# A change to a kernel

A Trainium2 kernel in raw Bass. Each change is traced through the code before it is run; then its result is given, and at the end why.

## The inputs

From the reference program:

~~~python
kernel_name = 'mk_xattn_ffn_d4_seqx_r4_8193b8'
~~~

The reference program's inputs, by name, type and shape:

~~~text
x: float32 [8, 512, 256]
ctx_1024: float32 [8, 512, 256]
L0_xattn_Wq: float32 [256, 256]
L0_xattn_bq: float32 [256]
L0_xattn_Wk: float32 [256, 256]
L0_xattn_bk: float32 [256]
L0_xattn_Wv: float32 [256, 256]
L0_xattn_bv: float32 [256]
L0_xattn_Wo: float32 [256, 256]
L0_xattn_bo: float32 [256]
L0_ffn_Wq: float32 [256, 256]
L0_ffn_bq: float32 [256]
L0_ffn_Wk: float32 [256, 256]
L0_ffn_bk: float32 [256]
L0_ffn_Wv: float32 [256, 256]
L0_ffn_bv: float32 [256]
L0_ffn_Wp: float32 [256, 256]
L0_ffn_bp: float32 [256]
L0_ffn_Wr: float32 [15, 256]
L0_ffn_br: float32 [15]
L0_ffn_Ws: float32 [2, 256]
L0_ffn_bs: float32 [2]
L0_ffn_temperature: float32 [16, 1, 1]
L0_ffn_query_embedding: float32 [16, 1, 16]
L1_xattn_wq: float32 [256, 256]
L1_xattn_bq: float32 [256]
L1_xattn_wk: float32 [256, 256]
L1_xattn_bk: float32 [256]
L1_xattn_wv: float32 [256, 256]
L1_xattn_bv: float32 [256]
L1_xattn_wo: float32 [256, 256]
L1_xattn_bo: float32 [256]
L1_ffn_w_fc: float32 [1024, 256]
L1_ffn_b_fc: float32 [1024]
L1_ffn_w_proj: float32 [256, 1024]
L1_ffn_b_proj: float32 [256]
L2_xattn_Wq: float32 [256, 256]
L2_xattn_bq: float32 [256]
L2_xattn_Wk: float32 [256, 256]
L2_xattn_bk: float32 [256]
L2_xattn_Wv: float32 [256, 256]
L2_xattn_bv: float32 [256]
L2_xattn_Wp: float32 [256, 256]
L2_xattn_bp: float32 [256]
L2_ffn_W1: float32 [1024, 256]
L2_ffn_b1: float32 [1024]
L2_ffn_W2: float32 [256, 1024]
L2_ffn_b2: float32 [256]
L3_xattn_Wq: float32 [256, 1024]
L3_xattn_Wk: float32 [256, 1024]
L3_xattn_Wv: float32 [256, 1024]
L3_xattn_Wk_ip: float32 [256, 1024]
L3_xattn_Wv_ip: float32 [256, 1024]
L3_xattn_Wk_ap: float32 [256, 1024]
L3_xattn_Wv_ap: float32 [256, 1024]
L3_xattn_Wo: float32 [1024, 256]
L3_xattn_bo: float32 [256]
L3_xattn_rel_k: float32 [33, 64]
L3_xattn_rel_v: float32 [33, 64]
L3_xattn_alpha: float32 []
L3_xattn_beta: float32 []
L3_ffn_Wg: float32 [8, 256, 256]
L3_ffn_Wu: float32 [8, 256, 256]
L3_ffn_Wd: float32 [8, 256, 256]
L3_ffn_Wr: float32 [256, 8]
L3_ffn_temperature: float32 [1]
~~~

## The kernel

This version passes the check below. Parts that the changes do not touch are left out, as marked.

~~~python
from contextlib import ExitStack
import concourse.bass as bass
from concourse import mybir
F32 = mybir.dt.float32
BF16 = mybir.dt.bfloat16
U32 = mybir.dt.uint32
ALU = mybir.AluOpType
ACT = mybir.ActivationFunctionType
AX = mybir.AxisListType
P = 128
SEQS = 8
S = 512
D = 256
TILES = S // P
C = D // P
# ... lines 16 to 33 left out
    def sb(self, name, shape, dt):
        return self.stack.enter_context(self.nc.sbuf_tensor(f"{self.name}_{name}", shape, dt))
    def ps(self, name, shape, dt):
        return self.stack.enter_context(self.nc.psum_tensor(f"{self.name}_{name}", shape, dt))
    def sem(self, name):
        self.sems.append(self.nc.alloc_semaphore(f"{self.name}_{name}"))
        return self.sems[-1]
# ... lines 41 to 44 left out
        self.number, self.parity, self.later = number, number % 2, number > 0
        self.there = 0 <= number < ITEMS
        self.layer, self.seq = number // SEQS, number % SEQS
        self.cross = self.layer != 1
        self.kind = "cross" if self.cross else "mixture"
# ... lines 50 to 56 left out
    def rows(self, x_sb, t, n):
        return x_sb[:, self.seq * TILES + t:self.seq * TILES + t + n, :]
STEPS = 32
def rounds(steps):
    for number in range(-2, ITEMS + 1):
# ... lines 62 to 74 left out
    if what in ("k", "xnT", "q", "qT"):
# ... lines 76 to 78 left out
    if what in ("hT", "gates", "y") or (what, c) == ("raw", 3):
        return -1
    return 0
def softmax_attentions(nc, T, G, name, kind):
# ... lines 83 to 85 left out
    x_sb, ident, identb, own_rows = G["x"], G["ident"], G["identb"], G["own"]
    with Phase(nc, name) as ph:
        shapes = {"wk": [P, C, D], "wq": [P, C, D], "bqk": [P, 2, C], "wv": [P, C, D], "bv": [P, D], "bo": [P, D],
                  "wo": [P, C, D]}
        more = {"bq": [P, D], "qe": [P, C], "temp": [P, C], "wgate": [P, C, 17], "bgate": [P, TILES, 17]}
# ... lines 91 to 94 left out
        stats = ph.sb("stats", [P, TILES, 6], F32)
        wait_spot = ph.sb("wait_spot", [P, 1], F32)
        mv = ph.sb("mv", [P, TILES, 2], F32)
        vareps = ph.sb("vareps", [P, TILES], F32)
        rstd = ph.sb("rstd", [P, TILES], F32)
        xn = ph.sb("xn", [P, TILES, D], F32)
# ... lines 101 to 139 left out
        ps_t = ph.ps("ps_t", [P, S], F32)
        weights_in = {layer: ph.sem(f"{layer}_weights_in") for layer in LAYERS}
# ... lines 142 to 144 left out
        bn_done, stats_ready, vareps_ready, rstd_ready, xn_ready, biased = (
            ph.sem("bn_done"), ph.sem("stats_ready"), ph.sem("vareps_ready"), ph.sem("rstd_ready"),
            ph.sem("xn_ready"), ph.sem("biased"))
        k_step, k_split, q_step, q_split = ph.sem("k_step"), ph.sem("k_split"), ph.sem("q_step"), ph.sem("q_split")
# ... lines 149 to 160 left out
        taken = {w: ph.sem(f"{w}_taken") for w in sorted(kinds)}
# ... lines 162 to 236 left out
                nc.gpsimd.tensor_tensor(vareps[:], mv[:, :, 1], G["eps"][:].broadcast_to([P, TILES]),
                                        ALU.add).then_inc(vareps_ready, 1)
                pool.wait_ge(vareps_ready, q.count(1, 1))
                nc.gpsimd.tensor_tensor(rstd[:], vareps[:], G["neghalf"][:].broadcast_to([P, TILES]),
                                        ALU.pow).then_inc(rstd_ready, 1)
# ... lines 242 to 261 left out
                nc.gpsimd.tensor_tensor(rnorm[:], qlen[:], G["neghalf"][:].broadcast_to([P, TILES * HEADS]),
                                        ALU.pow).then_inc(rnorm_ready, 1)
# ... lines 264 to 316 left out
            def moments(q):
                dve.wait_ge(bn_done, q.count(TILES, TILES))
                V.memset(wait_spot[:], 0.0)
                for t in range(TILES):
                    V.bn_aggr(mv[:, t, :], stats[:, t, :]).then_inc(stats_ready, 1)
            def normalised(q, tiles):
                if tiles[0] == 0:
                    dve.wait_ge(rstd_ready, q.count(1, 1))
                for t in tiles:
                    V.tensor_scalar(xn[:, t, :], q.rows(x_sb, t, 1).rearrange("p a d -> p (a d)"),
                                    mv[:, t, 0:1], rstd[:, t:t + 1], ALU.subtract, ALU.mult).then_inc(xn_ready, 1)
# ... lines 328 to 547 left out
        def _(pe):
# ... lines 549 to 582 left out
            def turned(src, c):
                for t in range(TILES):
                    i = nc.tensor.transpose(ps_t[:, t * P:(t + 1) * P], src[:, t, c * P:(c + 1) * P], ident[:])
                return i
            def projected(w, c, moving):
                for ci in range(C):
                    i = nc.tensor.matmul(ps_t[:], w[:, ci, c * P:(c + 1) * P], moving[:, ci, :],
                                         start=(ci == 0), stop=(ci == C - 1))
                return i
# ... lines 592 to 648 left out
            def steps(q):
# ... lines 650 to 652 left out
                for n in range(STEPS):
                    for k, (mine, w, c) in enumerate(due(q, n)):
                        last = due(q, n)[k - 1] if k else occupant(q, n)
                        if last is not None:
                            theirs, what, part = last
# ... lines 658 to 677 left out
def build(nc, T, phases):
    with ExitStack() as st:
        G = {
            "x": st.enter_context(nc.sbuf_tensor("x_res", [P, SEQS * TILES, D], F32)),
            "ident": st.enter_context(nc.sbuf_tensor("ident", [P, P], F32)),
            "identb": st.enter_context(nc.sbuf_tensor("identb", [P, P], BF16)),
            "own": st.enter_context(nc.sbuf_tensor("own", [P, 4, P], F32)),
            "neghalf": st.enter_context(nc.sbuf_tensor("neghalf", [P, 1], F32)),
            "eps": st.enter_context(nc.sbuf_tensor("eps", [P, 1], F32)),
            "one": st.enter_context(nc.sbuf_tensor("one", [P, 1], F32)),
# ... lines 688 to 692 left out
        with nc.Block() as block:
# ... lines 694 to 699 left out
            def _(dve):
                nc.vector.memset(G["eps"][:], LN_EPS).then_inc(consts, 1)
                nc.vector.memset(G["one"][:], 1.0).then_inc(consts, 1)
                nc.vector.memset(G["neghalf"][:], -0.5).then_inc(consts, 1)
                dve.wait_ge(loaded, 32)
                nc.vector.tensor_copy(G["identb"][:], G["ident"][:]).then_inc(consts, 1)
                dve.wait_ge(consts, 4)
        for f, name, kind in PHASES:
# ... lines 708 to 717 left out
class Norm:
    def __init__(self, ph, turned=F32, width=1):
        self.stats = ph.sb("stats", [P, TILES, 6], F32)
        self.wait_spot = ph.sb("wait_spot", [P, 1], F32)
        self.mv = ph.sb("mv", [P, TILES, 2], F32)
        self.vareps = ph.sb("vareps", [P, TILES], F32)
        self.rstd = ph.sb("rstd", [P, TILES], F32)
        self.xn = ph.sb("xn", [P, TILES, D], F32)
        self.bn_done, self.stats_ready = ph.sem("bn_done"), ph.sem("stats_ready")
        self.ve_ready, self.rstd_ready, self.xn_ready = ph.sem("ve_ready"), ph.sem("rstd_ready"), ph.sem("xn_ready")
    def moments(self, nc, dve, G, seq):
        x_sb = G["x"]
        for t in range(TILES):
            nc.vector.bn_stats(self.stats[:, t, :], x_sb[:, bass.ds(seq * TILES + t, 1), :]
                               .rearrange("p a d -> p (a d)")).then_inc(self.bn_done, 1)
        dve.wait_ge(self.bn_done, seq * TILES + TILES)
        nc.vector.memset(self.wait_spot[:], 0.0)
        for t in range(TILES):
            nc.vector.bn_aggr(self.mv[:, t, :], self.stats[:, t, :]).then_inc(self.stats_ready, 1)
    def normalised(self, nc, dve, G, seq):
        dve.wait_ge(self.rstd_ready, seq + 1)
        for t in range(TILES):
            i = nc.vector.tensor_scalar(self.xn[:, t, :], G["x"][:, bass.ds(seq * TILES + t, 1), :]
                                        .rearrange("p a d -> p (a d)"), self.mv[:, t, 0:1],
                                        self.rstd[:, t:t + 1], ALU.subtract, ALU.mult)
        i.then_inc(self.xn_ready, 1)
    def deviation(self, nc, pool, G, seq):
        pool.wait_ge(self.stats_ready, seq * TILES + TILES)
        nc.gpsimd.tensor_tensor(self.vareps[:], self.mv[:, :, 1], G["eps"][:].broadcast_to([P, TILES]),
                                ALU.add).then_inc(self.ve_ready, 1)
        pool.wait_ge(self.ve_ready, seq + 1)
        nc.gpsimd.tensor_tensor(self.rstd[:], self.vareps[:], G["neghalf"][:].broadcast_to([P, TILES]),
                                ALU.pow).then_inc(self.rstd_ready, 1)
def over_sequences(engine, body):
    with engine.Fori(0, SEQS - 1) as seq:
        body(seq, True)
    body(SEQS - 1, False)
BLOCK = 32
EXPONENT = 0x7F800000
# ... lines 757 to 1041 stand in the diff
    with Phase(nc, name) as ph:
        nm = Norm(ph)
        wq = ph.sb("wq", [P, C, D], F32)
        wkv = ph.sb("wkv", [P, C, 2 * D], F32)
        wo = ph.sb("wo", [P, C, D], F32)
        bqk = ph.sb("bqk", [P, 2, D], F32)
        bv = ph.sb("bv", [P, D], F32)
        bo = ph.sb("bo", [P, D], F32)
        mask = ph.sb("mask", [P, P + H8], F32)
        kv_in = ph.sb("kv_in", [P, C, S], F32)
# ... lines 1052 to 1054 left out
        total = ph.sb("total", [P, 2, TILES * HEADS], F32)
# ... lines 1056 to 1065 left out
        weights_in, kv_free, kv_here = ph.sem("weights_in"), ph.sem("kv_free"), ph.sem("kv_here")
# ... lines 1067 to 1071 left out
        hT_ps, hT_ready, y_ps, x_done, biased = (ph.sem("hT_ps"), ph.sem("hT_ready"), ph.sem("y_ps"),
                                                 ph.sem("x_done"), ph.sem("biased"))
        set_up = ph.sem("set_up")
        W = T[name]
# ... lines 1076 to 1078 left out
        def _(sp):
            for dst, key in ((wq, "wq"), (wkv, "wkv"), (bqk, "bqk"), (bv, "bv"), (wo, "wo"), (bo, "bo"),
                             (mask, "mask")):
                sp.dma_start(dst[:], W[key]).then_inc(weights_in, 16)
# ... lines 1083 to 1087 left out
        def _(pool):
            nm.deviation(nc, pool, G, 0)
            nc.gpsimd.memset(vx[:], 1.0).then_inc(set_up, 1)
            pool.sem_inc(kv_free, 1)
            pool.wait_ge(weights_in, 16 * NW)
            def body(seq, more):
                if more:
                    nm.deviation(nc, pool, G, seq + 1)
                pool.wait_ge(nm.xn_ready, seq + 1)
                xs = x_sb[:, bass.ds(seq * TILES, TILES), :]
                nc.gpsimd.tensor_tensor(xs, xs, bo[:].unsqueeze(1).broadcast_to([P, TILES, D]),
                                        ALU.add).then_inc(biased, 1)
            over_sequences(pool, body)
        @block.vector
        def _(dve):
# ... lines 1103 to 1167 left out
            def body(seq, more):
# ... lines 1169 to 1180 left out
                xs = x_sb[:, bass.ds(seq * TILES, TILES), :]
# ... lines 1182 to 1193 left out
        def _(act):
            def turned(seq):
                act.wait_ge(xnT_ps, seq + 1)
                nc.scalar.copy(xnT[:], ps_c[:]).then_inc(xnT_ready, 1)
# ... lines 1198 to 1203 left out
            def body(seq, more):
                act.wait_ge(qT_ps, seq + 1)
                nc.scalar.copy(qT[:], ps_b[:]).then_inc(qT_ready, 1)
                if more:
                    key_exponentials(seq + 1)
                    turned(seq + 1)
                act.wait_ge(hT_ps, seq + 1)
                nc.scalar.copy(hT[:], ps_c[:]).then_inc(hT_ready, 1)
                if more:
                    query_exponentials(seq + 1)
# ... lines 1214 to 1295 left out
    x_sb, ident = G["x"], G["ident"]
    KH = HID // P
    with Phase(nc, name) as ph:
        nm = Norm(ph)
# ... lines 1300 to 1314 left out
        ps_h = ph.ps("ps_h", [P, 4, 512], F32)
        ps_y = ph.ps("ps_y", [P, 2, 512], F32)
        weights_in, w_step, sum_ps, w_quant = (ph.sem("weights_in"), ph.sem("w_step"), ph.sem("sum_ps"),
                                               ph.sem("w_quant"))
        xnT_ps, xnT_ready, h_ps, h_ready, y_ps = (ph.sem("xnT_ps"), ph.sem("xnT_ready"), ph.sem("h_ps"),
                                                  ph.sem("h_ready"), ph.sem("y_ps"))
        x_done, biased, x_step, x_split = ph.sem("x_done"), ph.sem("biased"), ph.sem("x_step"), ph.sem("x_split")
        high_ready, rest_ready, mid_ready = ph.sem("high_ready"), ph.sem("rest_ready"), ph.sem("mid_ready")
        W = T[name]
# ... lines 1324 to 1401 left out
            def turned(seq):
                act.wait_ge(xnT_ps, seq + 1)
                nc.scalar.copy(xnT[:], ps_x[:]).then_inc(xnT_ready, 1)
            def body(seq, more):
                for f in range(KH):
                    act.wait_ge(h_ps, seq * KH + f + 1)
                    if f >= 4:
                        act.wait_ge(h_ready, seq * KH + f - 3)
                    nc.scalar.activation(hf[:, f % 4], ps_h[:, f % 4], ACT.Relu, bias=b1[:, f:f + 1])
                    nc.scalar.activation(hparts[:, 0, f], ps_h[:, f % 4], ACT.Relu,
                                         bias=b1[:, f:f + 1]).then_inc(high_ready, 1)
                if more:
                    turned(seq + 1)
# ... lines 1415 to 1458 left out
    x_sb, ident = G["x"], G["ident"]
    E = EXPERTS
    with Phase(nc, name) as ph:
        nm = Norm(ph)
# ... lines 1463 to 1467 left out
        earlier = ph.sb("earlier", [P, E, E], F32)
# ... lines 1469 to 1478 left out
        ps_y = ph.ps("ps_y", [P, 2, 512], F32)
        ps_x = ph.ps("ps_x", [P, 2, 512], F32)
        weights_in, set_up = ph.sem("weights_in"), ph.sem("set_up")
        xnT_ps, xnT_ready, r_ps, r_step, r_exp1, r_exp2 = (ph.sem("xnT_ps"), ph.sem("xnT_ready"), ph.sem("r_ps"),
                                                           ph.sem("r_step"), ph.sem("r_exp1"), ph.sem("r_exp2"))
        gu_ps, act_ready, h_ready, y_ps, y_taken = (ph.sem("gu_ps"), ph.sem("act_ready"), ph.sem("h_ready"),
                                                    ph.sem("y_ps"), ph.sem("y_taken"))
        r_exp1s, weights_ready = ph.sem("r_last"), ph.sem("weights_ready")
        experts_in = [ph.sem("first_experts_in"), ph.sem("last_experts_in")]
        W = T[name]
# ... lines 1489 to 1501 left out
            def body(seq, more):
                if more:
                    nm.deviation(nc, pool, G, seq + 1)
# ... lines 1505 to 1574 left out
            def summed(seq, e, tiles):
                for t in tiles:
                    n = TILES * e + t
                    dve.wait_ge(y_ps, seq * E * TILES + n + 1)
                    if e >= 1:
                        dve.wait_ge(y_taken, seq * E * TILES + n - TILES + 1)
                    xt = x_sb[:, bass.ds(seq * TILES + t, 1), :].rearrange("p a d -> p (a d)")
                    V.scalar_tensor_tensor(out=xt, in0=ps_y[:, n % 2, 0:D], scalar=r["weights"][:, t, e:e + 1],
                                           in1=xt, op0=ALU.mult, op1=ALU.add).then_inc(y_taken, 1)
# ... lines 1584 to 1607 left out
            def turned(seq):
                act.wait_ge(xnT_ps, seq + 1)
                nc.scalar.copy(xnT[:], ps_x[:]).then_inc(xnT_ready, 1)
# ... lines 1611 to 1622 left out
            def body(seq, more):
                for n in range(2, 2 * E):
                    silu(seq, n)
                if more:
                    turned(seq + 1)
                    router_exponentials(seq + 1)
                    for n in range(2):
                        act.wait_ge(h_ready, seq * 2 * E + 2 * E + n - 1)
                        silu(seq + 1, n)
# ... lines 1632 to 1713 left out
    def rows(self, x_sb, t, n):
        return x_sb[:, bass.ds(self.count(TILES, t), n), :]
# ... lines 1716 to 1725 left out
    for what, c in FILLS[p]:
# ... lines 1727 to 1753 left out
    for seq in range(SEQS):
# ... lines 1755 to 1757 left out
def streams_attention(nc, T, G, name, kind):
    x_sb, ident = G["x"], G["ident"]
    SCALE = DIMH ** -0.5
    with Phase(nc, name) as ph:
        nm = Norm(ph)
        ahead = G["streams"]
        wq, wo = ahead["wq"], ahead["wo"]
# ... lines 1765 to 1792 left out
        ps = ph.ps("ps", [P, 8, 512], F32)
        SB, TB, OB, PJ = 0, 4, 6, 7
        weights_in, rel_zeroed, tanh_done, set_up = (ph.sem("weights_in"), ph.sem("rel_zeroed"), ph.sem("tanh_done"),
                                                     ph.sem("set_up"))
        kv_here, kvm_zeroed, kvm_ready = ph.sem("kv_here"), ph.sem("kvm_zeroed"), ph.sem("kvm_ready")
        in_bank = {w: ph.sem(f"{w}_ps") for w in (*FILL_PER, "X")}
        taken = {w: ph.sem(f"{w}_taken") for w in (*FILL_PER, "X")}
# ... lines 1800 to 1806 left out
        rs_ready, biased = ph.sem("rs_ready"), ph.sem("biased")
        W = T[name]
# ... lines 1809 to 1984 left out
        def _(act):
# ... lines 1986 to 2010 left out
            def exps(q, n, first):
# ... lines 2012 to 2014 left out
                for e in range(2):
                    for s, (a, b) in enumerate(SEGMENTS):
                        i = nc.scalar.activation(pexp[:, n % 4, e, a:b], ps[:, SB + 2 * (n % 2) + e, a:b], ACT.Exp,
                                                 bias=nmax[:, n % 4, s, e:e + 1], accum_out=sums[:, n % 4, s, e:e + 1])
                i.then_inc(exp_done, 1)
            def turned(q, m, e, first):
                act.wait_ge(pt_ps, q.count(2 * LAST, 2 * m + e + 1))
                if e == 0 and not (first and m < 2):
                    act.wait_ge(pv_done, q.count(LAST, m - 1))
                nc.scalar.copy(pT[:, m % 2, e], ps[:, TB + e]).then_inc(pt_ready, 1)
            def heads_out(q, b, first):
                gd, half = b // 2, b % 2
# ... lines 2027 to 2051 left out
        def _(pe):
# ... lines 2053 to 2107 left out
            def scores(q, n, first):
# ... lines 2109 to 2114 left out
                for e in range(2):
                    half = slice(DIMH * e, DIMH * (e + 1))
                    bank = SB + 2 * (n % 2) + e
# ... lines 2118 to 2151 left out
            def steps(q, g, first, last):
                for p in range(PAIRS):
# ... lines 2154 to 2157 left out
                    for k, (w, c) in enumerate(due):
# ... lines 2159 to 2162 left out
                        turn(q, n - 2, 1, first)
                    if g >= 0 and there(n - 3, first, last):
                        values(q, n - 3, first)
                    for k, (w, c) in enumerate(due):
                        if k > 0:
                            fill(q, g, p, k, w, c, first, last)
            over_groups(steps)
def more_arrays(A, arrays, chunked, columns, rows):
    import numpy as np
    def outer(w):
# ... lines 2173 to 2180 stand in the diff
    arrays["L2x.bqk"] = np.stack([rows(A["L2_xattn_bq"]), rows(A["L2_xattn_bk"])], 1)
    arrays["L2x.bv"] = rows(A["L2_xattn_bv"])
    arrays["L2x.bo"] = rows(A["L2_xattn_bp"])
    eye8 = np.eye(8, dtype=np.float32)
    arrays["L2x.mask"] = np.concatenate([np.kron(eye8, np.ones((16, 16), np.float32)),
                                         np.kron(eye8, np.ones((16, 1), np.float32))], 1)
    arrays["L2f.w1"] = chunked(A["L2_ffn_W1"].T)
    arrays["L2f.w2"] = chunked(A["L2_ffn_W2"].T)
    arrays["L2f.b1"] = columns(A["L2_ffn_b1"])
    arrays["L2f.b2"] = rows(A["L2_ffn_b2"])
    arrays["L3x.wq"] = chunked(A["L3_xattn_Wq"])
    for s, end in enumerate(("", "_ip", "_ap")):
# ... lines 2193 to 2217 left out
def more_scratch(nc, T):
    T["rel_scratch"] = nc.dram_tensor("rel_scratch", (P, GH, SKEW), F32, kind="Internal").ap()
    T["prob_scratch"] = nc.dram_tensor("prob_scratch", (P, GH, SKEW), F32, kind="Internal").ap()
# ... lines 2221 to 2229 left out
def kernel(**inputs):
# ... lines 2231 to 2233 left out
    A = {k: np.asarray(v) for k, v in inputs.items()}
    def chunked(w):
        return np.ascontiguousarray(w.reshape(w.shape[0] // 128, 128, w.shape[1]).transpose(1, 0, 2))
    def columns(b):
        return np.ascontiguousarray(b.reshape(-1, 128).T)
    def rows(b):
        return np.ascontiguousarray(np.broadcast_to(b, (128,) + b.shape))
    arrays = {"x": A["x"], "ctxT": np.ascontiguousarray(
        A["ctx_1024"].transpose(0, 2, 1).reshape(8, 2, 128, 512).transpose(0, 2, 1, 3)),
        "ident": np.eye(128, dtype=np.float32)}
# ... lines 2244 to 2262 left out
    arrays = {k: np.ascontiguousarray(v) for k, v in arrays.items()
              if "." not in k or k.split(".")[0] in ALL_PHASES}
    nc = _bacc.Bacc("TRN2", target_bir_lowering=False, num_devices=1)
    T = {}
# ... lines 2267 to 2272 left out
    T["parts_scratch"] = nc.dram_tensor("parts_scratch", (2, 3, 2, 128, 512), BF16, kind="Internal").ap()
    more_scratch(nc, T)
    T["out"] = nc.dram_tensor("out_x", (8, 512, 256), F32, kind="ExternalOutput").ap()
# ... lines 2276 to 2278 left out
~~~

## The check

Each version is built for the chip and then run in the instruction-level simulator with its race detector on. The run must end, and the outputs must be finite and agree with the reference within bounds. A version can fail by a data race, a semaphore race, a deadlock, NaN or inf, wrong values, a read of memory that it has not written, or a refusal by the build. The simulator fills memory that was never written with NaN and refuses most reads of bytes that still belong to an earlier tile. The race detector takes semaphore waits and drains, with what follows from them, as order. Queue order serves between TensorE's matmuls and transposes, except in the row-tile case below; on another engine it does not order a compute instruction's write after an earlier compute instruction's read, whatever the distance. It also counts as data races, when nothing orders them, two engines on one PSUM bank and 32-partition quadrant, reads included; two matmuls from different row tiles of one tiling mode into one bank and quadrant; and two Pool instructions in which different Q7 cores both read or both write the same 16 partitions, the cores being counted from each operand's start partition. A wait on an engine's compute instruction covers its earlier compute instructions. Most reads of SBUF or PSUM bytes last written under another tensor's name are refused, padding included.

## Change 1, to the kernel above

~~~diff
--- before.py
+++ after.py
@@ -757,285 +757,286 @@
 ROUND = 1.5 * 2.0 ** 20
 TINY = 2.0 ** -126
 HID = 1024
+def bias_rows():
+    return ((0, 32), (32, 64), (64, 96))
 def quantised_ffn(nc, T, G, name, kind):
     x_sb, ident, identb = G["x"], G["ident"], G["identb"]
     FB = HID // BLOCK
-    KB = D // BLOCK
     KH = HID // P
+    UNITS = SEQS * TILES
     with Phase(nc, name) as ph:
-        nm = Norm(ph)
+        stats = ph.sb("stats", [P, TILES, 6], F32)
+        mv = ph.sb("mv", [P, TILES, 2], F32)
+        wait_spot = ph.sb("wait_spot", [P, 1], F32)
+        negone = ph.sb("negone", [P, 1], F32)
+        exponent = ph.sb("exponent", [P, 1], U32)
+        rounding = ph.sb("rounding", [P, 1], F32)
+        vareps = ph.sb("vareps", [P, TILES], F32)
+        negmean = ph.sb("negmean", [P, TILES], F32)
+        rstd = ph.sb("rstd", [P, TILES], F32)
+        shift = ph.sb("shift", [P, TILES], F32)
+        xn = ph.sb("xn", [P, TILES, D], F32)
         wfc = ph.sb("wfc", [P, KH, D], F32)
         wpr = ph.sb("wpr", [P, C, HID], F32)
-        wtmp = ph.sb("wtmp", [P, 2, 2048], F32)
         wfcq = ph.sb("wfcq", [P, KH, D], BF16)
         wprq = ph.sb("wprq", [P, C, HID], BF16)
         wfcT = ph.sb("wfcT", [P, C, HID], BF16)
         wprT = ph.sb("wprT", [P, KH, D], BF16)
-        wmax = ph.sb("wmax", [P, 2, 64], F32)
-        wmag = ph.sb("wmag", [P, 2, 64], F32)
-        bfc = ph.sb("bfc", [1, HID], F32)
-        bfc_rest = ph.sb("bfc_rest", [1, 2, HID], F32)
-        bparts = ph.sb("bparts", [1, 3, HID], BF16)
-        ones_row = ph.sb("ones_row", [1, P], BF16)
-        bpr = ph.sb("bpr", [P, D], F32)
-        xmax = ph.sb("xmax", [P, TILES * KB], F32)
-        xmag = ph.sb("xmag", [P, TILES * KB], F32)
-        xsum = ph.sb("xsum", [P, TILES, D], F32)
+        bias = ph.sb("bias", [96, HID + D], F32)
+        bparts = ph.sb("bparts", [96, HID + D], BF16)
+        three = ph.sb("three", [96, P], BF16)
+        peak = ph.sb("peak", [P, 2, FB], F32)
+        mag = ph.sb("mag", [P, 2, FB], F32)
+        total = ph.sb("total", [P, 2, HID], F32)
         xq = ph.sb("xq", [P, TILES, D], BF16)
-        xqT = ph.sb("xqT", [P, C, S], BF16)
+        xqT = ph.sb("xqT", [P, 2, C, S], BF16)
         hg = ph.sb("hg", [P, 2, HID], F32)
-        hmax = ph.sb("hmax", [P, 2, FB], F32)
-        hmag = ph.sb("hmag", [P, 2, FB], F32)
-        hsum = ph.sb("hsum", [P, 2, HID], F32)
         hq = ph.sb("hq", [P, 2, HID], BF16)
         hqT = ph.sb("hqT", [P, 2, KH, P], BF16)
         ps_h = ph.ps("ps_h", [P, 2, HID], F32)
         ps_t = ph.ps("ps_t", [P, 2, KH, P], BF16)
         ps_y = ph.ps("ps_y", [P, 2, 512], F32)
-        weights_in, w_step, w_quant = ph.sem("weights_in"), ph.sem("w_step"), ph.sem("w_quant")
-        w_ps, w_turned = ph.sem("w_ps"), ph.sem("w_turned")
-        q_step, xq_ready, xqT_ps, xqT_ready = (ph.sem("q_step"), ph.sem("xq_ready"), ph.sem("xqT_ps"),
-                                               ph.sem("xqT_ready"))
-        h_ps, hg_ready, hmag_ready, hsum_ready = (ph.sem("h_ps"), ph.sem("hg_ready"), ph.sem("hmag_ready"),
-                                                  ph.sem("hsum_ready"))
-        h_step, hq_ready, hqT_ps, hqT_ready = (ph.sem("h_step"), ph.sem("hq_ready"), ph.sem("hqT_ps"),
-                                               ph.sem("hqT_ready"))
-        y_ps, x_done, biased = ph.sem("y_ps"), ph.sem("x_done"), ph.sem("biased")
+        wfc_in = [ph.sem(f"wfc{h}_in") for h in range(2)]
+        wpr_in, bias_in = ph.sem("wpr_in"), ph.sem("bias_in")
+        constants, bn_done, stats_ready, rstd_ready, xn_ready = (
+            ph.sem("constants"), ph.sem("bn_done"), ph.sem("stats_ready"), ph.sem("rstd_ready"), ph.sem("xn_ready"))
+        pool_step, bias_high, bias_rest, bias_mid, bias_low = (
+            ph.sem("pool_step"), ph.sem("bias_high"), ph.sem("bias_rest"), ph.sem("bias_mid"), ph.sem("bias_low"))
+        q_step, total_ready, quantised = ph.sem("q_step"), ph.sem("total_ready"), ph.sem("quantised")
+        turn_ps, turn_taken = ph.sem("turn_ps"), ph.sem("turn_taken")
+        h_ps, hg_ready, y_ps, y_taken = ph.sem("h_ps"), ph.sem("hg_ready"), ph.sem("y_ps"), ph.sem("y_taken")
         W = T[name]
         block = ph.stack.enter_context(nc.Block())
         def blocks(a):
             return a.rearrange("p (n b) -> p n b", b=BLOCK)
+        def of_x(seq):
+            return ("x", seq)
+        def of_hidden(u):
+            return ("hidden", u)
+        order = [of_x(0), ("wfc", 0), ("wfc", 1), ("wpr", 0), ("wpr", 1)]
+        for u in range(UNITS):
+            order += [of_hidden(u)] + [of_x(u // TILES + 1)] * (u % TILES == 1 and u // TILES < SEQS - 1)
+        number = {what: n for n, what in enumerate(order)}
         @block.sync
         def _(sp):
-            for dst, key in ((wfc, "wfc"), (wpr, "wpr"), (bfc, "bfc"), (bpr, "bpr")):
-                sp.dma_start(dst[:], W[key]).then_inc(weights_in, 16)
+            for h in range(2):
+                sp.dma_start(wfc[:, 4 * h:4 * h + 4], W["wfc"][:, 4 * h:4 * h + 4]).then_inc(wfc_in[h], 16)
+            sp.dma_start(bias[:], W["bias"]).then_inc(bias_in, 16)
+            sp.dma_start(wpr[:], W["wpr"]).then_inc(wpr_in, 16)
         @block.gpsimd
         def _(pool):
-            pool.wait_ge(weights_in, 64)
-            nm.deviation(nc, pool, G, 0)
-            def body(seq, more):
-                pool.wait_ge(nm.xn_ready, seq + 1)
-                xs = x_sb[:, bass.ds(seq * TILES, TILES), :]
-                nc.gpsimd.tensor_tensor(xs, xs, bpr[:].unsqueeze(1).broadcast_to([P, TILES, D]),
-                                        ALU.add).then_inc(biased, 1)
-                for t in range(TILES):
-                    pool.wait_ge(hmag_ready, seq * TILES + t + 1)
-                    nc.gpsimd.tensor_tensor(blocks(hsum[:, t % 2]), blocks(hg[:, t % 2]),
-                                            hmag[:, t % 2].unsqueeze(2).broadcast_to([P, FB, BLOCK]),
-                                            ALU.add).then_inc(hsum_ready, 1)
-                    if more and t == 0:
-                        nm.deviation(nc, pool, G, seq + 1)
-            over_sequences(pool, body)
+            nc.gpsimd.memset(negone[:], -1.0).then_inc(pool_step, 1)
+            pool.wait_ge(pool_step, 1)
+            def deviation(seq):
+                pool.wait_ge(stats_ready, seq * TILES + TILES)
+                nc.gpsimd.tensor_tensor(negmean[:], mv[:, :, 0], negone[:].broadcast_to([P, TILES]),
+                                        ALU.mult).then_inc(pool_step, 1)
+                nc.gpsimd.tensor_tensor(vareps[:], mv[:, :, 1], G["eps"][:].broadcast_to([P, TILES]),
+                                        ALU.add).then_inc(pool_step, 1)
+                pool.wait_ge(pool_step, 3 * seq + 3)
+                nc.gpsimd.tensor_tensor(rstd[:], vareps[:], G["neghalf"][:].broadcast_to([P, TILES]),
+                                        ALU.pow).then_inc(pool_step, 1)
+                pool.wait_ge(pool_step, 3 * seq + 4)
+                nc.gpsimd.tensor_tensor(shift[:], negmean[:], rstd[:], ALU.mult).then_inc(rstd_ready, 1)
+            def rounded(what):
+                n = number[what]
+                slot = n % 2
+                kind, i = what
+                out = {"x": xq[:].rearrange("p t d -> p (t d)"),
+                       "wfc": wfcq[:, 4 * (i % 2):4 * (i % 2) + 4].rearrange("p a b -> p (a b)"),
+                       "wpr": wprq[:, i % 2], "hidden": hq[:, i % 2]}[kind]
+                pool.wait_ge(total_ready, n + 1)
+                if kind == "x" and i:
+                    pool.wait_ge(turn_ps, number[of_x(i - 1)] + 1)
+                if kind == "hidden" and i >= 2:
+                    pool.wait_ge(turn_ps, number[of_hidden(i - 2)] + 1)
+                nc.gpsimd.tensor_tensor(blocks(out), blocks(total[:, slot]),
+                                        mag[:, slot].unsqueeze(2).broadcast_to([P, FB, BLOCK]),
+                                        ALU.subtract).then_inc(quantised, 1)
+            deviation(0)
+            pool.wait_ge(bias_high, 1)
+            nc.gpsimd.tensor_tensor(bias[:], bias[:], bparts[:], ALU.subtract).then_inc(bias_rest, 1)
+            pool.wait_ge(bias_rest, 1)
+            rounded(of_x(0))
+            rounded(("wfc", 0))
+            pool.wait_ge(bias_mid, 2)
+            pool.wait_ge(quantised, 2)
+            nc.gpsimd.tensor_tensor(bparts[64:96], bias[64:96], bparts[64:96], ALU.subtract).then_inc(bias_low, 1)
+            pool.wait_ge(bias_low, 1)
+            rounded(("wfc", 1))
+            rounded(("wpr", 0))
+            rounded(("wpr", 1))
+            for u in range(UNITS):
+                seq, t = u // TILES, u % TILES
+                rounded(of_hidden(u))
+                if t == 0 and seq < SEQS - 1:
+                    deviation(seq + 1)
+                if t == 1 and seq < SEQS - 1:
+                    rounded(of_x(seq + 1))
         @block.vector
         def _(dve):
-            nm.moments(nc, dve, G, 0)
-            nm.normalised(nc, dve, G, 0)
-            dve.wait_ge(weights_in, 64)
-            for k, (w, wq) in enumerate(((wfc, wfcq), (wpr, wprq))):
-                flat = w[:].rearrange("p a b -> p (a b)")
-                nc.vector.tensor_reduce(wmax[:, k], blocks(flat), AX.X, ALU.max,
-                                        apply_absolute_value=True).then_inc(w_step, 1)
-                dve.wait_ge(w_step, 5 * k + 1)
-                nc.vector.tensor_scalar(wmax[:, k], wmax[:, k], TINY, None, ALU.max).then_inc(w_step, 1)
-                dve.wait_ge(w_step, 5 * k + 2)
-                nc.vector.tensor_scalar(wmag[:, k].bitcast(U32), wmax[:, k].bitcast(U32), EXPONENT, None,
-                                        ALU.bitwise_and).then_inc(w_step, 1)
-                dve.wait_ge(w_step, 5 * k + 3)
-                nc.vector.tensor_scalar(wmax[:, k], wmag[:, k], ROUND, None, ALU.mult).then_inc(w_step, 1)
-                dve.wait_ge(w_step, 5 * k + 4)
-                mag = wmax[:, k].unsqueeze(2).broadcast_to([P, 64, BLOCK])
-                nc.vector.tensor_tensor(blocks(wtmp[:, k]), blocks(flat), mag, ALU.add).then_inc(w_step, 1)
-                dve.wait_ge(w_step, 5 * k + 5)
-                nc.vector.tensor_tensor(blocks(wq[:].rearrange("p a b -> p (a b)")), blocks(wtmp[:, k]), mag,
-                                        ALU.subtract).then_inc(w_quant, 1)
-            nc.vector.memset(ones_row[:], 1.0).then_inc(w_step, 1)
-            nc.vector.tensor_copy(bparts[:, 0], bfc[:]).then_inc(w_step, 1)
-            dve.wait_ge(w_step, 12)
-            nc.vector.tensor_tensor(bfc_rest[:, 0], bfc[:], bparts[:, 0], ALU.subtract).then_inc(w_step, 1)
-            dve.wait_ge(w_step, 13)
-            nc.vector.tensor_copy(bparts[:, 1], bfc_rest[:, 0]).then_inc(w_step, 1)
-            dve.wait_ge(w_step, 14)
-            nc.vector.tensor_tensor(bparts[:, 2], bfc_rest[:, 0], bparts[:, 1], ALU.subtract).then_inc(w_quant, 1)
-            def quantised(seq):
-                dve.wait_ge(nm.xn_ready, seq + 1)
-                xf = nm.xn[:].rearrange("p t d -> p (t d)")
-                nc.vector.tensor_reduce(xmax[:], blocks(xf), AX.X, ALU.max,
-                                        apply_absolute_value=True).then_inc(q_step, 1)
-                dve.wait_ge(q_step, seq * 5 + 1)
-                nc.vector.tensor_scalar(xmax[:], xmax[:], TINY, None, ALU.max).then_inc(q_step, 1)
-                dve.wait_ge(q_step, seq * 5 + 2)
-                nc.vector.tensor_scalar(xmag[:].bitcast(U32), xmax[:].bitcast(U32), EXPONENT, None,
-                                        ALU.bitwise_and).then_inc(q_step, 1)
-                dve.wait_ge(q_step, seq * 5 + 3)
-                nc.vector.tensor_scalar(xmax[:], xmag[:], ROUND, None, ALU.mult).then_inc(q_step, 1)
-                dve.wait_ge(q_step, seq * 5 + 4)
-                mag = xmax[:].unsqueeze(2).broadcast_to([P, TILES * KB, BLOCK])
-                xsf = xsum[:].rearrange("p t d -> p (t d)")
-                nc.vector.tensor_tensor(blocks(xsf), blocks(xf), mag, ALU.add).then_inc(q_step, 1)
-                dve.wait_ge(q_step, seq * 5 + 5)
-                nc.vector.tensor_tensor(blocks(xq[:].rearrange("p t d -> p (t d)")), blocks(xsf), mag,
-                                        ALU.subtract).then_inc(xq_ready, 1)
-            def magnitudes(seq, t):
-                b = t % 2
-                base = seq * TILES * 3 + 3 * t
-                dve.wait_ge(hg_ready, seq * TILES + t + 1)
-                nc.vector.tensor_reduce(hmax[:, b], blocks(hg[:, b]), AX.X, ALU.max,
-                                        apply_absolute_value=True).then_inc(h_step, 1)
-                dve.wait_ge(h_step, base + 1)
-                nc.vector.tensor_scalar(hmax[:, b], hmax[:, b], TINY, None, ALU.max).then_inc(h_step, 1)
-                dve.wait_ge(h_step, base + 2)
-                nc.vector.tensor_scalar(hmax[:, b].bitcast(U32), hmax[:, b].bitcast(U32), EXPONENT, None,
-                                        ALU.bitwise_and).then_inc(h_step, 1)
-                dve.wait_ge(h_step, base + 3)
-                nc.vector.tensor_scalar(hmag[:, b], hmax[:, b], ROUND, None, ALU.mult).then_inc(hmag_ready, 1)
-            def rounded(seq, t):
-                b = t % 2
-                dve.wait_ge(hsum_ready, seq * TILES + t + 1)
-                if t >= 2:
-                    dve.wait_ge(hqT_ps, seq * TILES + t - 1)
-                nc.vector.tensor_tensor(blocks(hq[:, b]), blocks(hsum[:, b]),
-                                        hmag[:, b].unsqueeze(2).broadcast_to([P, FB, BLOCK]),
-                                        ALU.subtract).then_inc(hq_ready, 1)
-            def body(seq, more):
-                magnitudes(seq, 1)
-                rounded(seq, 0)
-                if more:
-                    nm.moments(nc, dve, G, seq + 1)
-                magnitudes(seq, 2)
-                rounded(seq, 1)
-                if more:
-                    nm.normalised(nc, dve, G, seq + 1)
-                    quantised(seq + 1)
-                magnitudes(seq, 3)
-                rounded(seq, 2)
-                rounded(seq, 3)
-                if more:
-                    magnitudes(seq + 1, 0)
-                dve.wait_ge(biased, seq + 1)
+            V = nc.vector
+            V.memset(exponent[:], EXPONENT).then_inc(constants, 1)
+            V.memset(rounding[:], ROUND).then_inc(constants, 1)
+            V.memset(three[:], 0.0).then_inc(constants, 1)
+            dve.wait_ge(constants, 3)
+            for first, _ in bias_rows():
+                V.memset(three[first:first + 1], 1.0).then_inc(constants, 1)
+            def moments(seq):
                 for t in range(TILES):
-                    dve.wait_ge(y_ps, seq * TILES + 2 * (t // 2) + 2)
-                    xt = x_sb[:, bass.ds(seq * TILES + t, 1), :].rearrange("p a d -> p (a d)")
-                    nc.vector.tensor_tensor(xt, xt, ps_y[:, t // 2, (t % 2) * D:(t % 2) * D + D],
-                                            ALU.add).then_inc(x_done, 1)
-            dve.sem_inc(x_done, 1)
-            quantised(0)
-            magnitudes(0, 0)
-            over_sequences(dve, body)
-            dve.wait_ge(x_done, SEQS * TILES + 1)
+                    V.bn_stats(stats[:, t, :], x_sb[:, seq * TILES + t, :]).then_inc(bn_done, 1)
+                dve.wait_ge(bn_done, seq * TILES + TILES)
+                V.memset(wait_spot[:], 0.0)
+                if seq:
+                    dve.wait_ge(rstd_ready, seq)
+                for t in range(TILES):
+                    V.bn_aggr(mv[:, t, :], stats[:, t, :]).then_inc(stats_ready, 1)
+            def raised(what, source):
+                n = number[what]
+                slot = n % 2
+                V.tensor_reduce(peak[:, slot], blocks(source), AX.X, ALU.max,
+                                apply_absolute_value=True).then_inc(q_step, 1)
+                dve.wait_ge(q_step, 3 * n + 1)
+                V.tensor_tensor(peak[:, slot].bitcast(U32), peak[:, slot].bitcast(U32),
+                                exponent[:].broadcast_to([P, FB]), ALU.bitwise_and).then_inc(q_step, 1)
+                dve.wait_ge(q_step, 3 * n + 2)
+                if n >= 2:
+                    dve.wait_ge(quantised, n - 1)
+                V.scalar_tensor_tensor(out=mag[:, slot], in0=peak[:, slot], scalar=TINY,
+                                       in1=rounding[:].broadcast_to([P, FB]), op0=ALU.max,
+                                       op1=ALU.mult).then_inc(q_step, 1)
+                dve.wait_ge(q_step, 3 * n + 3)
+                V.tensor_tensor(blocks(total[:, slot]), blocks(source),
+                                mag[:, slot].unsqueeze(2).broadcast_to([P, FB, BLOCK]),
+                                ALU.add).then_inc(total_ready, 1)
+            def raised_x(seq):
+                dve.wait_ge(xn_ready, seq + 1)
+                raised(of_x(seq), xn[:].rearrange("p t d -> p (t d)"))
+            moments(0)
+            raised_x(0)
+            for h in range(2):
+                dve.wait_ge(wfc_in[h], 16)
+                raised(("wfc", h), wfc[:, 4 * h:4 * h + 4].rearrange("p a b -> p (a b)"))
+            dve.wait_ge(wpr_in, 16)
+            for c in range(C):
+                raised(("wpr", c), wpr[:, c])
+            for u in range(UNITS):
+                seq, t = u // TILES, u % TILES
+                dve.wait_ge(hg_ready, u + 1)
+                raised(of_hidden(u), hg[:, u % 2])
+                if t == 0 and seq < SEQS - 1:
+                    moments(seq + 1)
+                if t == 1 and seq < SEQS - 1:
+                    raised_x(seq + 1)
         @block.scalar
         def _(act):
-            for k in range(4):
-                act.wait_ge(w_ps, k + 1)
-                dst = wfcT[:, k // 2, 512 * (k % 2):512 * (k % 2) + 512] if k < 4 else None
-                nc.scalar.copy(dst, ps_t[:, k % 2, 0:4].rearrange("p a b -> p (a b)")).then_inc(w_turned, 1)
-            for k in range(8):
-                act.wait_ge(w_ps, k + 5)
-                nc.scalar.copy(wprT[:, k, :], ps_t[:, k % 2, 0:2].rearrange("p a b -> p (a b)")).then_inc(w_turned, 1)
-            def inputs_turned(seq):
-                act.wait_ge(xqT_ps, seq + 1)
-                nc.scalar.copy(xqT[:].rearrange("p c s -> p (c s)"),
-                               ps_t[:, 0].rearrange("p a b -> p (a b)")).then_inc(xqT_ready, 1)
-            def gelu(seq, t):
-                act.wait_ge(h_ps, seq * TILES + t + 1)
-                if t >= 2:
-                    act.wait_ge(hsum_ready, seq * TILES + t - 1)
-                nc.scalar.activation(hg[:, t % 2], ps_h[:, t % 2], ACT.Gelu).then_inc(hg_ready, 1)
-            def turned(seq, t):
-                act.wait_ge(hqT_ps, seq * TILES + t + 1)
-                nc.scalar.copy(hqT[:, t % 2], ps_t[:, t % 2]).then_inc(hqT_ready, 1)
-            def body(seq, more):
-                gelu(seq, 2)
-                turned(seq, 0)
-                gelu(seq, 3)
-                turned(seq, 1)
-                turned(seq, 2)
-                if more:
-                    inputs_turned(seq + 1)
-                turned(seq, 3)
-                if more:
-                    gelu(seq + 1, 0)
-                    gelu(seq + 1, 1)
-            inputs_turned(0)
-            gelu(0, 0)
-            gelu(0, 1)
-            over_sequences(act, body)
+            def normalised(seq):
+                act.wait_ge(rstd_ready, seq + 1)
+                if seq:
+                    act.wait_ge(total_ready, number[of_x(seq - 1)] + 1)
+                for t in range(TILES):
+                    i = nc.scalar.activation(xn[:, t, :], x_sb[:, seq * TILES + t, :], ACT.Identity,
+                                             bias=shift[:, t:t + 1], scale=rstd[:, t:t + 1])
+                i.then_inc(xn_ready, 1)
+            def taken(what):
+                n = number[what]
+                kind, i = what
+                src = ps_t[:, n % 2]
+                dst = {"x": xqT[:, i % 2].rearrange("p c s -> p (c s)"), "wfc": wfcT[:, :, 512 * (i % 2):512 * (i % 2) + 512],
+                       "wpr": wprT[:, :, P * (i % 2):P * (i % 2) + P], "hidden": hqT[:, i % 2]}[kind]
+                src = {"x": src.rearrange("p a b -> p (a b)"),
+                       "wfc": src.rearrange("p (c a) b -> p c (a b)", c=C)}.get(kind, src)
+                act.wait_ge(turn_ps, n + 1)
+                if kind == "hidden" and i >= 2:
+                    act.wait_ge(y_ps, i - 1)
+                nc.scalar.copy(dst, src).then_inc(turn_taken, 1)
+            def gelu(u):
+                act.wait_ge(h_ps, u + 1)
+                if u >= 2:
+                    act.wait_ge(total_ready, number[of_hidden(u - 2)] + 1)
+                nc.scalar.activation(hg[:, u % 2], ps_h[:, u % 2], ACT.Gelu).then_inc(hg_ready, 1)
+            def summed(u):
+                act.wait_ge(y_ps, u + 1)
+                nc.scalar.copy(x_sb[:, u, :], ps_y[:, (u // 2) % 2, (u % 2) * D:(u % 2) * D + D]).then_inc(y_taken, 1)
+            normalised(0)
+            act.wait_ge(bias_in, 16)
+            nc.scalar.copy(bparts[:], bias[:]).then_inc(bias_high, 1)
+            taken(of_x(0))
+            act.wait_ge(bias_rest, 1)
+            for a, b in bias_rows()[1:]:
+                nc.scalar.copy(bparts[a:b], bias[a:b]).then_inc(bias_mid, 1)
+            taken(("wfc", 0))
+            taken(("wfc", 1))
+            gelu(0)
+            taken(("wpr", 0))
+            gelu(1)
+            taken(("wpr", 1))
+            for u in range(UNITS):
+                seq, t = u // TILES, u % TILES
+                taken(of_hidden(u))
+                if u + 2 < UNITS:
+                    gelu(u + 2)
+                if t == 0 and seq < SEQS - 1:
+                    normalised(seq + 1)
+                summed(u)
+                if t == 1 and seq < SEQS - 1:
+                    taken(of_x(seq + 1))
+            act.wait_ge(y_taken, UNITS)
         @block.tensor
         def _(pe):
-            pe.wait_ge(w_quant, 1)
-            for k in range(4):
-                if k >= 2:
-                    pe.wait_ge(w_turned, k - 1)
-                for j in range(4):
-                    i = nc.tensor.transpose(ps_t[:, k % 2, j], wfcq[:, 4 * (k % 2) + j,
-                                                                    (k // 2) * P:(k // 2) * P + P], identb[:])
-                i.then_inc(w_ps, 1)
-            pe.wait_ge(w_quant, 2)
-            for k in range(KH):
-                pe.wait_ge(w_turned, k + 3)
-                for j in range(C):
-                    i = nc.tensor.transpose(ps_t[:, k % 2, j], wprq[:, j, k * P:(k + 1) * P], identb[:])
-                i.then_inc(w_ps, 1)
-            pe.wait_ge(w_turned, 12)
-            pe.wait_ge(w_quant, 3)
-            def turn_inputs(seq):
-                pe.wait_ge(xq_ready, seq + 1)
-                for c in range(C):
-                    for t in range(TILES):
-                        i = nc.tensor.transpose(ps_t[:, 0, 4 * c + t], xq[:, t, c * P:(c + 1) * P], identb[:])
-                i.then_inc(xqT_ps, 1)
-            def hidden(seq, t):
-                if t >= 2:
-                    pe.wait_ge(hg_ready, seq * TILES + t - 1)
+            def turned(what):
+                n = number[what]
+                kind, i = what
+                pe.wait_ge(quantised, n + 1)
+                if n >= 2:
+                    pe.wait_ge(turn_taken, n - 1)
+                for k in range(KH):
+                    part = {"x": xq[:, k % TILES, (k // TILES) * P:(k // TILES) * P + P],
+                            "wfc": wfcq[:, 4 * (i % 2) + k % 4, (k // 4) * P:(k // 4) * P + P],
+                            "wpr": wprq[:, i % 2, k * P:(k + 1) * P], "hidden": hq[:, i % 2, k * P:(k + 1) * P]}[kind]
+                    m = nc.tensor.transpose(ps_t[:, n % 2, k], part, identb[:])
+                m.then_inc(turn_ps, 1)
+            def hidden(u):
+                seq, t = u // TILES, u % TILES
+                if t == 0:
+                    pe.wait_ge(turn_taken, number[of_x(seq)] + 1)
+                if u >= 2:
+                    pe.wait_ge(hg_ready, u - 1)
                 for half in range(2):
-                    bank = ps_h[:, t % 2, 512 * half:512 * half + 512]
-                    for part in range(3):
-                        nc.tensor.matmul(bank, ones_row[:], bparts[:, part, 512 * half:512 * half + 512],
-                                         start=(part == 0), stop=False)
+                    columns = slice(512 * half, 512 * half + 512)
+                    nc.tensor.matmul(ps_h[:, u % 2, columns], three[:], bparts[:, columns], start=True, stop=False)
                     for ci in range(C):
-                        i = nc.tensor.matmul(bank, xqT[:, ci, t * P:(t + 1) * P],
-                                             wfcT[:, ci, 512 * half:512 * half + 512],
-                                             start=False, stop=(ci == C - 1))
+                        i = nc.tensor.matmul(ps_h[:, u % 2, columns], xqT[:, seq % 2, ci, t * P:(t + 1) * P],
+                                             wfcT[:, ci, columns], start=False, stop=(ci == C - 1))
                 i.then_inc(h_ps, 1)
-            def turn_hidden(seq, t):
-                pe.wait_ge(hq_ready, seq * TILES + t + 1)
-                if t >= 2:
-                    pe.wait_ge(hqT_ready, seq * TILES + t - 1)
+            def projected(u):
+                out = ps_y[:, (u // 2) % 2, (u % 2) * D:(u % 2) * D + D]
+                if u >= 4:
+                    pe.wait_ge(y_taken, u - 3)
+                nc.tensor.matmul(out, ident[:], x_sb[:, u, :], start=True, stop=False)
+                nc.tensor.matmul(out, three[:], bparts[:, HID:], start=False, stop=False)
+                pe.wait_ge(turn_taken, number[of_hidden(u)] + 1)
                 for k in range(KH):
-                    i = nc.tensor.transpose(ps_t[:, t % 2, k], hq[:, t % 2, k * P:(k + 1) * P], identb[:])
-                i.then_inc(hqT_ps, 1)
-            def project(seq, t):
-                pe.wait_ge(hqT_ready, seq * TILES + t + 1)
-                for k in range(KH):
-                    i = nc.tensor.matmul(ps_y[:, t // 2, (t % 2) * D:(t % 2) * D + D], hqT[:, t % 2, k],
-                                         wprT[:, k, :], start=(k == 0), stop=(k == KH - 1))
+                    i = nc.tensor.matmul(out, hqT[:, u % 2, k], wprT[:, k, :], start=False, stop=(k == KH - 1))
                 i.then_inc(y_ps, 1)
-            def body(seq, more):
-                hidden(seq, 2)
-                turn_hidden(seq, 0)
-                hidden(seq, 3)
-                turn_hidden(seq, 1)
-                pe.wait_ge(x_done, seq * TILES + 1)
-                project(seq, 0)
-                turn_hidden(seq, 2)
-                project(seq, 1)
-                if more:
-                    pe.wait_ge(hqT_ready, seq * TILES + 3)
-                    turn_inputs(seq + 1)
-                turn_hidden(seq, 3)
-                project(seq, 2)
-                if more:
-                    pe.wait_ge(xqT_ready, seq + 2)
-                    pe.wait_ge(hg_ready, seq * TILES + 3)
-                    hidden(seq + 1, 0)
-                project(seq, 3)
-                if more:
-                    pe.wait_ge(hg_ready, seq * TILES + 4)
-                    hidden(seq + 1, 1)
-            turn_inputs(0)
-            pe.wait_ge(xqT_ready, 1)
-            hidden(0, 0)
-            hidden(0, 1)
-            over_sequences(pe, body)
+            turned(of_x(0))
+            turned(("wfc", 0))
+            turned(("wfc", 1))
+            pe.wait_ge(turn_taken, number[("wfc", 1)] + 1)
+            pe.wait_ge(constants, 6)
+            pe.wait_ge(bias_low, 1)
+            hidden(0)
+            hidden(1)
+            turned(("wpr", 0))
+            turned(("wpr", 1))
+            for u in range(UNITS):
+                seq, t = u // TILES, u % TILES
+                turned(of_hidden(u))
+                if u + 2 < UNITS:
+                    hidden(u + 2)
+                projected(u)
+                if t == 1 and seq < SEQS - 1:
+                    turned(of_x(seq + 1))
 def feature_attention(nc, T, G, name, kind):
     x_sb, ident = G["x"], G["ident"]
     H8 = P // HD
@@ -2173,8 +2174,7 @@
         return np.ascontiguousarray(w.reshape(w.shape[0] // 128, 128, w.shape[1]).transpose(1, 0, 2))
     arrays["L1f.wfc"] = outer(A["L1_ffn_w_fc"])
     arrays["L1f.wpr"] = outer(A["L1_ffn_w_proj"])
-    arrays["L1f.bfc"] = A["L1_ffn_b_fc"][None]
-    arrays["L1f.bpr"] = rows(A["L1_ffn_b_proj"])
+    arrays["L1f.bias"] = rows(np.concatenate([A["L1_ffn_b_fc"], A["L1_ffn_b_proj"]]))[:96]
     arrays["L2x.wq"] = chunked(A["L2_xattn_Wq"].T)
     arrays["L2x.wkv"] = chunked(np.concatenate([A["L2_xattn_Wk"].T, A["L2_xattn_Wv"].T], 1))
     arrays["L2x.wo"] = chunked(A["L2_xattn_Wp"].T)
~~~

### Trace

1. Hunks in order.
   - Hunk 1, names: adds `bias_rows`, drops `KB`, adds `UNITS` = 32.
   - Tiles: `Norm` is opened out into separate tiles with `negmean`, `shift` and constants. `wtmp`, `xsum`, `hsum`, the three bias tiles and `bpr` go. `bias`, `bparts`, `three`, `peak`, `mag`, `total` come, and `xqT` is doubled. PSUM shapes stay `ps_h`, `ps_t`, `ps_y`.
   - Semaphores: all new; a global `order`/`number` sequences the quantisations.
   - SP: four loads on four semaphores.
   - Pool: deviation, bias split, the final subtract.
   - DVE: moments and the first three quantising steps.
   - ACT: normalising, bias copies, evacuations, Gelu, and the copy of `ps_y` into `x_sb`.
   - PE: transposes, hidden matmuls, a projection that adds x and bias in PSUM.
   - Hunk 2: one `L1f.bias` array of 96 rows.

2. Space and loads. Removed tiles (`wtmp` alone is 16 KiB) exceed the new ones (`bias` 5 KiB, `bparts` 2.5 KiB, `xqT` +2 KiB). PSUM is 8 KiB + 4 KiB + 4 KiB = 8 banks. The bias array is 96 x 1280, matching `[96, HID + D]`. Each load has its own semaphore and waits for 16.

3. Bias split. ACT writes all 96 rows of `bparts` after `bias_in`; Pool subtracts after `bias_high`; ACT rewrites rows 32:64 and 64:96 after `bias_rest`; Pool makes the low part after `bias_mid` 2. `three` holds zeros except rows 0, 32, 64, which are ones, so the K=96 matmul adds high + mid + low. PE waits for `constants` 6 = 3 + 3 and `bias_low` 1. Is the Pool instruction on `[64:96]` a core conflict? There its cores 0 and 1 serve partitions that cores 4 and 5 served before. `pool.wait_ge(quantised, 2)` before and `pool.wait_ge(bias_low, 1)` after order both neighbours. Closed.

4. Deviation counts. `pool_step` is 1 after the memset, then rises by 3 a sequence: for seq 0 the waits are 3 and 4, for seq 7 they are 24 and 25; the sums 1+3·7+2 and 1+3·7+3 agree. Can `negmean` be overwritten while the previous `shift` reads it? Pool waits on `stats_ready`, whose bn_aggr follows `dve.wait_ge(rstd_ready, seq)`. ACT's reads of `shift` and `rstd` precede `xn_ready`, which DVE awaits in `raised_x` before the next moments. `stats` is rewritten only after that same chain passed Pool's wait on the earlier bn_aggr. Closed.

5. Order numbers. x0=0, wfc 1 and 2, wpr 3 and 4, hidden0=5, hidden1=6, x1=7, hidden2=8, hidden3=9. DVE, Pool, PE and ACT all place x after t==1, so each engine follows the same order. `q_step` rises by 3 per number and waits are 3n+1, 3n+2, 3n+3. `mag` and `total` slot n%2 are rewritten after `quantised` n-1, which covers n-2. `peak` slot reuse follows the 3(n-2)+3 wait. The mask is now applied before the maximum with TINY; for a zero or subnormal peak the result is still TINY, so values agree.

6. Operands. Exponent 0x7F800000 is 255·2^23, exact even as fp32; the tensor is U32 and ready by `constants` 3. The scalar_tensor_tensor takes `peak`, an immediate and a broadcast `rounding`, all SBUF starting at partition 0. Pool touches only SBUF. `hg` is rewritten after `total_ready` of hidden(u-2); `xn` after that of x(seq-1); `hq` and `xq` after `turn_ps` of their previous readers. `wfcT` and `wprT` layouts: k//4 is the column half and k%4 the row block, matching `"p (c a) b -> p c (a b)"`. Closed.

7. `ps_t` and `ps_h`. `ps_t` slot n%2 is one bank; PE waits `turn_taken` n-1 before refilling, which covers number n-2. `ps_h` slot u%2 is two banks; PE waits `hg_ready` u-1, which covers gelu(u-2). PE and ACT are kept on different banks.

8. Deadlock at a middle trip, seq s, u=4s. DVE: hidden(4s), moments. Pool: rounded, deviation. ACT: taken, gelu(u+2), normalised(s+1), summed. PE: turned, hidden(u+2), projected. normalised awaits Pool's deviation, which awaits DVE's moments, which needs `hg_ready` 4s+1, already issued two trips before. At u=4s+2, PE's hidden(4s+4) needs ACT's taken(x(s+1)), which ended trip 4s+1. No cycle appears. On the last trips gelu and hidden are skipped by `u + 2 < UNITS` on both engines.

9. `ps_y`. The slice is `ps_y[:, (u // 2) % 2, (u % 2) * D:...]`: u=0 and u=1 lie in bank 0 (bytes 0-1023 and 1024-2047), u=2 and u=3 in bank 1. Bytes are safe: u=4 waits `y_taken` 1, the copy of u=0. Is the bank safe between neighbours? `summed(0)` waits only `act.wait_ge(y_ps, u + 1)`, that is 1, then ACT reads bank 0. PE's `projected(1)` starts with `nc.tensor.matmul(out, ident[:], x_sb[:, u, :], start=True, stop=False)` into bank 0. `if u >= 4:` gives it no wait.

10. Does an earlier PE wait cover `summed(0)`? Between `projected(0)` and this matmul, PE runs turned(hidden1), waiting `quantised` 7 and `turn_taken` 5, and hidden(3), waiting `hg_ready` 2. `turn_taken` 5 is the copy of wpr1; `hg_ready` 2 is gelu(1); `quantised` 7 comes through DVE and Pool from gelu(1) and older work. On ACT all of these precede `summed(0)`. The wait that would cover it, `pe.wait_ge(turn_taken, number[of_hidden(u)] + 1)` = 7 (ACT's taken(hidden1) follows `summed(0)`), stands after the first two matmuls. So the x matmul and the bias matmul of u=1 are unordered with ACT's read of bank 0.

11. Does it recur? u=3: waits are `turn_taken` 8 (x1, which ACT copies before `summed(2)`), `hg_ready` 4 (gelu(3), issued in trip 1). `summed(2)` on bank 1 stays unordered. u=5: `y_taken` 2 covers only `summed(1)`, not `summed(4)`. Every odd u has it. For even u=4, hidden(6) waits `hg_ready` 5, and gelu(4) in ACT's trip 2 follows `summed(1)`; that side closes. In the removed code DVE waited for `2 * (t // 2) + 2`, both halves of a bank, before reading; that went with the block.

12. The Trainium skill's PSUM page says a TensorE write and a ScalarE read on one bank and quadrant collide even on disjoint columns. Both cover all four quadrants here, and the check counts this pair unless ordered.

13. Weighing. Layout, counts, bias split and slot reuse close. The one fault is the `ps_y` bank shared by neighbouring units: `projected(1)`'s first two matmuls against `summed(0)`, unordered by any semaphore. The forecast is a data race in the form of a PSUM bank conflict.

Verdict before the run: it fails with a data race (chance of passing: 6 in 100).

### Result

The version failed with a data race.

~~~text
PsumBankConflict: PSUM bank conflict (core 0): Activation READ(L1f_ps_y) and the earlier PE WRITE(L1f_ps_y) both use PSUM bank 6, partitions 0-31, and nothing orders them: the earlier instruction is PE instruction #6588 and engine Activation is only synchronized with PE instructions through #6572.
Prior Instruction I-19899 :  PE Matmult out=[dt.float32@L1f_ps_y_set+256:[[1024, 128], [1, 256]]] in=[dt.bfloat16@L1f_bparts_set+1024:[[1280, 96], [1, 256]], dt.bfloat16@L1f_three_set:[[128, 96], [1, 128]]] start_tensor_calc=False stop_tensor_calc=False tile_size=(128, 128) tile_position=(0, 0) 
Current Instruction I-19494 : ACT TensorCopy wait:S[L1f_y_ps]>=1 out=[dt.float32@x_res_set:[[8192, 128], [1, 256]]] in=[dt.float32@L1f_ps_y_set:[[1024, 128], [1, 256]]]  update:S[L1f_y_taken]++1
~~~

## Trying a fix

Steps 9 to 11 found this. Activation's `I-19494` is `summed(0)`, waiting for `y_ps` 1; PE's `I-19899`, #6588, is the bias matmul of `projected(1)`, at `L1f_ps_y` +256. ACT is synchronized only through PE #6572. Neighbouring units need different banks, each refilled after its copy.

~~~diff
--- before.py
+++ after.py
@@ -958,5 +958,5 @@
             def summed(u):
                 act.wait_ge(y_ps, u + 1)
-                nc.scalar.copy(x_sb[:, u, :], ps_y[:, (u // 2) % 2, (u % 2) * D:(u % 2) * D + D]).then_inc(y_taken, 1)
+                nc.scalar.copy(x_sb[:, u, :], ps_y[:, u % 2, 0:D]).then_inc(y_taken, 1)
             normalised(0)
             act.wait_ge(bias_in, 16)
@@ -1011,7 +1011,7 @@
                 i.then_inc(h_ps, 1)
             def projected(u):
-                out = ps_y[:, (u // 2) % 2, (u % 2) * D:(u % 2) * D + D]
-                if u >= 4:
-                    pe.wait_ge(y_taken, u - 3)
+                out = ps_y[:, u % 2, 0:D]
+                if u >= 2:
+                    pe.wait_ge(y_taken, u - 1)
                 nc.tensor.matmul(out, ident[:], x_sb[:, u, :], start=True, stop=False)
                 nc.tensor.matmul(out, three[:], bparts[:, HID:], start=False, stop=False)
~~~

Units u and u+1 now use different banks, and `y_taken` u - 1 covers `summed(u - 2)`, the last reader of the bank being refilled. The tighter wait could deadlock, but that copy stands in ACT's trip u - 2 and, with what stands ahead of it there, needs only `y_ps` u - 1, work PE has issued by then and DVE and Pool steps of trip u - 2 or earlier, so no cycle appears. PSUM size is unchanged. What remains is a race or a value error that the first message hid. Chance of passing: 88 in 100.

The patched version passed the check.

The run confirms that a bank per unit, refilled only after its copy, removes the conflict for all units, and that the tighter wait does not deadlock. The patch cures the fault in the simulator's terms; the patched version was not run on a chip. The new `y_taken` wait alone leaves room for one outstanding copy out of `ps_y`, where the old one left room for three. It adds no order, though: before it starts `projected(u)`, PE has already waited in `projected(u - 1)` for `turn_taken` of hidden(u - 1), a copy that ACT makes after `summed(u - 2)`. The separate banks are therefore what removes the conflict. Half of each bank stays unused. The change is otherwise kept.

## Why change 1 failed

Between two engines, conflicts in PSUM go by bank and 32-partition quadrant, not by bytes: the check says so, and so does the Trainium skill's PSUM page. Before the change DVE read a bank only after both of its halves were written, and PE's `x_done` wait held the next sequence's projections until those reads were over.

A chip is exposed too: that page reports that a TensorE write and a ScalarE read on one bank and quadrant, even in disjoint columns, raise `PSUM_COLLISION` and mostly corrupt the read, if they overlap in time.

The trace in hindsight. Steps 9 to 11 decided it, and their counts hold when recounted, those for u=3, 4 and 5 included. Three side details are wrong, and the verdict rests on none of them. Step 1 calls all the semaphores new, but `q_step`, `h_ps`, `hg_ready` and `y_ps` stand in the removed code too. It also gives DVE three quantising steps, but `raised` issues four instructions (reduce, mask, maximum with multiply, add) before Pool's subtract. Step 6 gives the k//4 and k%4 rule to `wprT` as well as `wfcT`; it holds for `wfcT`, while for `wpr` k is the column block itself, which the plain copy into `wprT[:, :, ...]` keeps. The patched version keeps the bias split, the other counts and the other slot reuse, and its pass supports the conclusions of steps 3 to 8.

To carry over. When outputs in separate column ranges share a PSUM bank and quadrant, and one engine writes them while another reads them, check that every such write and read are ordered one way or the other. Either the read waits until the later output is written too, or the later output waits for the read, at its first matmul and not only at a later one.
